# Two-layer block: rotary attention with int8 FFN, thresholded attention with gated FFN

A Trainium2 kernel in Tile, and a series of changes to it. Each change is traced through the code, then its result is given.

The main loop takes fifteen trips `at`, two per batch but one for the last batch; the trips project queries, keys and values from `xnT[b]` for later trips, score 32-row blocks causally, soften them with a maximum subtracted, and weigh the values. TensorE fills eight single-bank PSUM tiles, ScalarE evicts and exponentiates, VectorE masks, reduces and transposes 32 by 32 blocks, GpSimd divides and adds, and the sync queue moves data. Inputs are normalised ahead of their use through the single "x" slot and the two "big" slots, stored to `xn_far`, and their absolute maximum in `amax` gives the scale of the int8 product. A tail finishes the attention and then runs the second layer batch by batch, reusing earlier tiles through views. The loop and the tail are traced under `tc.manual_schedule()`; semaphores from tracked tile accesses and slot releases order the engines and DMAs against one another.

## The inputs

The reference program's inputs, by name, type and shape:

~~~text
L0_attn_x: float32 [8, 512, 256]
L0_attn_Wq: float32 [256, 1024]
L0_attn_bq: float32 [1024]
L0_attn_Wk: float32 [256, 1024]
L0_attn_bk: float32 [1024]
L0_attn_Wv: float32 [256, 1024]
L0_attn_bv: float32 [1024]
L0_attn_Wo: float32 [1024, 256]
L0_attn_bo: float32 [256]
L0_ffn_weight_int8: int8 [256, 256]
L0_ffn_weight_scale: float32 [256, 1]
L0_ffn_bias: float32 [256]
L1_attn_compare_left: float32 [256, 64]
L1_attn_compare_right: float32 [256, 64]
L1_attn_threshold: float32 [1]
L1_attn_gate_bias: float32 [1]
L1_ffn_W_r: float32 [256, 256]
L1_ffn_W_k: float32 [256, 256]
L1_ffn_W_v: float32 [256, 256]
L1_ffn_mu_r: float32 [256]
L1_ffn_mu_k: float32 [256]
~~~

## The kernel

This version passes the check below.

~~~python
from contextlib import ExitStack
import concourse.bass as bass
import concourse.tile as tile
from concourse import mybir
from concourse.masks import make_causal_mask, make_identity
from concourse._compat import with_exitstack
F32 = mybir.dt.float32
BF16 = mybir.dt.bfloat16
I8 = mybir.dt.int8
AF = mybir.ActivationFunctionType
ALU = mybir.AluOpType
AX = mybir.AxisListType
PSUM = bass.MemoryType.PSUM
P = 128
B, S, D = 8, 512, 256
H, L = 16, 64
NT = S // P
NK = D // P
NG = H // 4
NP = H // 2
KC = 64
WARM = 13
LN_EPS = 1e-5
Q_EPS = 1e-5
MASKED = -8e9
BIG = 3.0e38
Q = 32
NH = NP // 4
UNITS = ((15,), (14, 0), (13, 1), (12, 2), (11, 3), (10, 4), (9, 5), (8, 6), (7,))
RUNS = (UNITS[0:2], UNITS[2:4], UNITS[4:6], UNITS[6:8], UNITS[8:9])
PLACE = {i: n for n, i in enumerate(i for us in UNITS for i in us)}
BIAS = 2 * S
TURNS = BIAS + 3 * NP
ROUND = 12582912.0
@with_exitstack
def two_layers(
    ctx: ExitStack, tc, x, turns, Wq, Wk, Wv, Wo, w8, rows, sides, second, gates, out,
):
    nc = tc.nc
    const = ctx.enter_context(tc.tile_pool(name="const", bufs=1))
    big = ctx.enter_context(tc.tile_pool(name="big", bufs=2))
    small = ctx.enter_context(tc.tile_pool(name="small", bufs=8))
    xpool = ctx.enter_context(tc.tile_pool(name="xpool", bufs=1))
    far = ctx.enter_context(tc.tile_pool(name="far", bufs=1, space=bass.MemoryType.DRAM))
    ps = ctx.enter_context(tc.tile_pool(name="ps", bufs=8, space=PSUM))
    def bank(name):
        return ps.tile([P, S], F32, tag="b", name=name)
    def whole(name, columns=S):
        t = big.tile([P, NK * (S + 1)], F32, tag="big", name=name)
        return t[:, : NK * columns].rearrange("p (k n) -> p k n", k=NK)
    def tokens(b):
        return x[b].rearrange("(t p) c -> p t c", p=P)
    def output_tile(name):
        return xpool.tile([P, NT, D], F32, tag="x1", name=name, bufs=3)
    x1_far = [far.tile([P, NT * D], F32, name=f"x1f_{b}") for b in range(B - 1)]
    xn_far = [far.tile([P, NK * S], F32, name=f"xnf_{b}") for b in range(B)]
    def load_x(b, parts=1):
        t = xpool.tile([P, NT, D], F32, tag="x", name=f"x_{b}")
        for h in range(parts):
            rows = slice(h * NT // parts, (h + 1) * NT // parts)
            nc.sync.dma_start(t[:, rows, :], tokens(b)[:, rows, :])
        return t
    cs = const.tile([P, TURNS], F32, name="cs")
    wqkv = [const.tile([P, NG, NK, 4 * L], F32, name=f"w{n}") for n in "qkv"]
    def load_group(which, g, n=1):
        nc.sync.dma_start(wqkv[which][:, g : g + n], (Wq, Wk, Wv)[which][:, g : g + n])
    x_next = [load_x(0, 2)]
    load_group(0, 0)
    load_group(1, 0)
    nc.sync.dma_start(cs, turns)
    load_group(0, 1)
    load_group(1, 1)
    load_group(2, 0, 2)
    ident = const.tile([P, P], F32, name="ident")
    make_identity(nc, ident)
    warm = bank("warm")
    for _ in range(WARM):
        nc.tensor.matmul(warm[:, :P], ident, ident, start=True, stop=True)
    cmask = const.tile([P, S], F32, name="cmask")
    nc.gpsimd.memset(cmask, 0.0)
    for j in range(4):
        own = cmask[j * Q : j * Q + Q, S - Q :]
        nc.gpsimd.affine_select(
            out=own, in_=own, compare_op=ALU.is_ge, fill=MASKED, base=0,
            pattern=[[-1, Q]], channel_multiplier=1,
        )
    mhalf = const.tile([P, NT], F32, name="mhalf")
    nc.gpsimd.memset(mhalf, -0.5)
    crl = const.tile([P, NK, 2 * KC], F32, name="crl")
    w2 = wqkv[1].rearrange("p g k n -> p (g k n)")[:, : 3 * NK * D].rearrange(
        "p (j k n) -> p j k n", j=3, k=NK
    )
    gs = const.tile([P, 2 * NK + 2], F32, name="gs")
    nmus = const.tile([P, 2 * NK], F32, name="nmus")
    tg = gs[:, 2 * NK :]
    w8b = const.tile([P, NK, D], BF16, name="w8b")
    rw = const.tile([P, 3, D], F32, name="rw")
    bob = rw[:, 1, :]
    xs = const.tile([P, 2], F32, name="xs")
    def load_second():
        nc.scalar.dma_start(crl, sides.rearrange("(k p) n -> p k n", p=P))
        nc.scalar.dma_start(gs, gates)
    def spread_second():
        nc.vector.tensor_scalar(crl[:, :, :KC], crl[:, :, :KC], 1.0 / D**0.5, None, ALU.mult)
        nc.vector.tensor_scalar(nmus, gs[:, : 2 * NK], -1.0, 1.0, ALU.mult, ALU.add)
    def statistics(src, name, parts=1):
        st = small.tile([P, NT, 6], F32, tag="st", name=f"st_{name}", bufs=2)
        mv = small.tile([P, NT, 2], F32, tag="mv", name=f"mv_{name}", bufs=2)
        ve = small.tile([P, NT], F32, tag="ve", name=f"ve_{name}", bufs=2)
        rstd = small.tile([P, NT], F32, tag="rstd", name=f"rstd_{name}", bufs=2)
        for h in range(parts):
            rows = slice(h * NT // parts, (h + 1) * NT // parts)
            for t in range(NT)[rows]:
                nc.vector.bn_stats(st[:, t, :], src[:, t, :])
            for t in range(NT)[rows]:
                nc.vector.bn_aggr(mv[:, t, :], st[:, t, :])
            nc.vector.tensor_scalar(ve[:, rows], mv[:, rows, 1], LN_EPS, None, ALU.add)
            nc.gpsimd.tensor_tensor(rstd[:, rows], ve[:, rows], mhalf[:, rows], ALU.pow)
        return mv, rstd
    def normalise(src, dst, stats):
        mv, rstd = stats
        for t in range(NT):
            nc.vector.tensor_scalar(
                dst[:, t, :], src[:, t, :], mv[:, t, 0:1], rstd[:, t : t + 1],
                ALU.subtract, ALU.mult,
            )
    x1s = {}
    def fetch_output(b, dst):
        x1s[b] = dst
        nc.sync.dma_start(dst.rearrange("p t n -> p (t n)"), x1_far[b])
    def fetch_input(b, r):
        nc.sync.dma_start(r.rearrange("p a n -> p (a n)"), xn_far[b])
        return r
    def quantise(b, r, xq):
        r = r.rearrange("p a n -> p (a n)")
        xq_ = xq.rearrange("p k n -> p (k n)")
        nc.gpsimd.tensor_scalar(r, r, xs[:, 1:2], ROUND, ALU.mult, ALU.add)
        nc.gpsimd.tensor_scalar(xq_, r, -ROUND, -128.0, ALU.add, ALU.max)
        nc.gpsimd.tensor_scalar(xq_, xq_, 127.0, 127.0, ALU.min, ALU.min)
    def clip(r, xq):
        r = r.rearrange("p a n -> p (a n)")
        xq_ = xq.rearrange("p k n -> p (k n)")
        nc.vector.tensor_scalar(xq_, r, -ROUND, -128.0, ALU.add, ALU.max)
        nc.vector.tensor_scalar(xq_, xq_, 127.0, 127.0, ALU.min, ALU.min)
    def add_quantised(b, half, xq, u):
        rows = slice(2 * half, 2 * half + 2)
        acc = bank(f"acc_{b}_{half}").rearrange("p (j n) -> p j n", j=2)
        for j in range(2):
            tok = bass.ts(2 * half + j, P)
            for k in range(NK):
                nc.tensor.matmul(
                    acc[:, j, :], xq[:, k, tok], w8b[:, k, :], start=(k == 0), stop=(k == NK - 1)
                )
        u = u.rearrange("p (j n) -> p j n", j=2)
        for j in range(2):
            nc.vector.scalar_tensor_tensor(
                u[:, j, :], acc[:, j, :], xs[:, 0:1], rw[:, 0, :], ALU.mult, ALU.mult
            )
        nc.gpsimd.tensor_tensor(x1s[b][:, rows, :], x1s[b][:, rows, :], u, ALU.add)
    xns, xts, mixed, lr, pcs, sums = {}, {}, {}, {}, {}, {}
    def norm(b, dst):
        xns[b] = dst
        stats = statistics(x1s[b], f"b{b}")
        return lambda: normalise(x1s[b], dst, stats)
    def turn_input(b, dst):
        nc.vector.memset(dst[:, :, 0:1], 0.0)
        for k in range(NK):
            pb = bank(f"pyt_{b}_{k}")
            for t in range(NT):
                nc.tensor.transpose(
                    pb[:, bass.ts(t, P)], xns[b][:, t, bass.ts(k, P)], ident
                )
            nc.scalar.copy(dst[:, k, 1:], pb)
        xts[b] = dst
    def sides_of(b, one, two):
        pb = bank(f"plr_{b}")
        for k in range(NK):
            nc.tensor.matmul(
                pb, crl[:, k, :], xts[b][:, k, 1:], start=(k == 0), stop=(k == NK - 1)
            )
        nc.scalar.copy(one, pb)
        nc.sync.dma_start(two[:KC, :], one[KC:, :])
        nc.sync.dma_start(two[KC:, :], one[:KC, :])
        lr[b] = one, two
    first_sides = wqkv[0].rearrange("p g k n -> p (g k n)")[:, : 2 * S].rearrange(
        "p (t s) -> p t s", t=2
    )
    with ExitStack() as c0:
        c0.enter_context(tc.manual_schedule())
        def pool(name, bufs, **kw):
            return c0.enter_context(tc.tile_pool(name=name, bufs=bufs, **kw))
        work = pool("work", 1)
        qk = pool("qk", 4)
        prob = pool("prob", 4)
        attp = pool("att", 4)
        away = pool("away", 2, space=bass.MemoryType.DRAM)
        def line(name):
            return work.tile([P, S], F32, tag="w", name=name, bufs=2)
        wo = work.tile([P, NP, D], F32, name="wo")
        rest = {}
        def load_rest():
            rest[0] = work.tile([P, NK, D // 4], mybir.dt.int32, tag="xq", name="w8i")
            for dst, src in (
                (wo, Wo.rearrange("(c p) n -> p c n", p=P)),
                (rest[0], w8.rearrange("(k p) n -> p k n", p=P)),
                (rw, rows.to_broadcast([P, 3 * D]).rearrange("p (r n) -> p r n", r=3)),
            ):
                nc.scalar.dma_start(dst, src)
        def spread_rest():
            nc.vector.tensor_copy(w8b, rest.pop(0).bitcast(I8))
            nc.gpsimd.tensor_tensor(bob, bob, rw[:, 2, :], ALU.add)
        xnT = {}
        amax = work.tile([P, B], F32, name="amax")
        normed, seen = {}, {}
        def look_at(b):
            xt = x_next.pop(0)
            seen[b] = xt, statistics(xt, f"a{b}", parts=2 if b == 0 else 1)
        def prepare(b):
            xt, stats = seen.pop(b)
            normalise(xt, xt, stats)
            normed[b] = xt
            nc.vector.tensor_reduce(
                amax[:, b : b + 1], xt, AX.XY, ALU.max, apply_absolute_value=True
            )
        def transpose_x(b):
            xn = normed.pop(b)
            xnT[b] = whole(f"xnT_{b}")
            for k in range(NK):
                pb = bank(f"pxt_{b}_{k}")
                for t in range(NT):
                    nc.tensor.transpose(
                        pb[:, bass.ts(t, P)], xn[:, t, bass.ts(k, P)], ident
                    )
                nc.scalar.copy(xnT[b][:, k, :], pb)
            nc.sync.dma_start(xn_far[b], xnT[b].rearrange("p k n -> p (k n)"))
        spread = {}
        def greatest():
            m = small.tile([P, 1], F32, tag="m", name="m", bufs=1)
            nc.vector.tensor_reduce(m, amax, AX.X, ALU.max)
            spread[0] = line("mm")[:, :P]
            nc.vector.tensor_copy(spread[0], m.to_broadcast([P, P]))
        def scale_of_x():
            pb = bank("pmax")
            nc.tensor.transpose(pb[:, :P], spread.pop(0), ident)
            g = small.tile([P, 1], F32, tag="g", name="g", bufs=1)
            nc.vector.tensor_reduce(g, pb[:, :P], AX.X, ALU.max)
            nc.vector.tensor_scalar(xs[:, 0:1], g, 1.0 / 127.0, Q_EPS, ALU.mult, ALU.max)
            nc.vector.reciprocal(xs[:, 1:2], xs[:, 0:1])
        atts = {}
        def fetch(b):
            x1s[b] = output_tile(f"x1_{b}")
            nc.sync.dma_start(x1s[b], tokens(b))
        def add_biases(b):
            for t in range(NT):
                nc.gpsimd.tensor_tensor(x1s[b][:, t, :], x1s[b][:, t, :], bob, ALU.add)
        products = {}
        def output_product(at, half):
            pw = bank(f"pw_{at}_{half}").rearrange("p (j n) -> p j n", j=2)
            for j in range(2):
                tok = bass.ts(2 * half + j, P)
                for p in range(4):
                    nc.tensor.matmul(
                        pw[:, j, :], atts[at, p][:, tok], wo[:, 4 * (at % NH) + p, :],
                        start=(p == 0), stop=(p == 3),
                    )
            products[at, half] = pw
        def add_output(at, half):
            b, g = divmod(at, NH)
            rows = slice(2 * half, 2 * half + 2)
            nc.vector.tensor_tensor(
                x1s[b][:, rows, :], products.pop((at, half)), x1s[b][:, rows, :], ALU.add
            )
            if g == NH - 1 and half == 1 and b < B - 1:
                nc.sync.dma_start(x1_far[b], x1s[b].rearrange("p t n -> p (t n)"))
        def finish(at):
            for half in range(2):
                output_product(at, half)
                add_output(at, half)
        heads_of, vs = {}, {}
        evicted, stores = {}, {}
        def project_qk(at, which):
            b, g = divmod(at, NG)
            w = wqkv[which]
            l, y = (
                work.tile([P, 2, S], F32, tag=tag, name=f"{tag}_{at}_{which}", bufs=2) for tag in "ly"
            )
            for t in range(2):
                pb = bank(f"pq_{at}_{which}_{t}")
                for k in range(NK):
                    nc.tensor.matmul(
                        pb, w[:, g, k, bass.ts(t, P)], xnT[b][:, k, :],
                        start=(k == 0), stop=(k == NK - 1),
                    )
                bias = BIAS + which * NP + 2 * g + t
                nc.scalar.activation(l[:, t, :], pb, AF.Identity, bias=cs[:, bias : bias + 1])
            for n in range(4):
                nc.sync.dma_start(y[bass.ts(n ^ 1, Q)], l[bass.ts(n, Q)])
            evicted[at, which] = l, y
        def turn_qk(at, which):
            l, y = evicted.pop((at, which))
            h = qk.tile([P, 2, S], F32, tag=f"h{which}", name=f"h_{at}_{which}")
            for dst, src, table in ((h, l, cs[:, :S]), (y, y, cs[:, S : 2 * S])):
                nc.vector.tensor_tensor(
                    dst, src, table[:, None, :].to_broadcast([P, 2, S]), ALU.mult
                )
            nc.gpsimd.tensor_tensor(h, h, y, ALU.add)
            heads_of[at, which] = h
        def project_v(at):
            b, g = divmod(at, NH)
            stores[at] = away.tile([4, P, NT * P], F32, tag="v", name=f"va_{at}")
            for half in range(2):
                v = work.tile([P, 4, 2, P], F32, tag="v", name=f"v_{at}_{half}", bufs=2)
                for j in range(2):
                    pb = bank(f"pv_{at}_{half}_{j}")
                    for k in range(NK):
                        nc.tensor.matmul(
                            pb.rearrange("p (g n) -> p g n", g=2),
                            xnT[b][:, k, bass.ts(2 * half + j, P)],
                            wqkv[2][:, 2 * g : 2 * g + 2, k, :],
                            start=(k == 0), stop=(k == NK - 1),
                        )
                    nc.scalar.copy(v[:, :, j, :], pb.rearrange("p (r n) -> p r n", r=4))
                nc.sync.dma_start(
                    stores[at][:, :, half * 2 * P : half * 2 * P + 2 * P].rearrange("r p n -> p r n"),
                    v.rearrange("p r t n -> p r (t n)"),
                )
        def load_v(at):
            there = stores.pop(at)
            vs[at] = work.tile([P, 4, NT, P], F32, tag="vr", name=f"vr_{at}")
            for j in range(4):
                nc.sync.dma_start(
                    vs[at][j * Q : j * Q + Q].rearrange("p c t n -> p c (t n)"),
                    there[j].rearrange("(c k) n -> k c n", c=4),
                )
        scored, chances, turned, sums_of, weighed = {}, {}, {}, {}, {}
        def scores(at, run):
            for us in RUNS[run]:
                banks = [bank(f"sc_{at}_{us[0]}_{e}") for e in range(2)]
                col = 0
                for i in us:
                    n = Q * (i + 1)
                    scored[at, i] = [b[:, col : col + n] for b in banks]
                    for j in range(4):
                        q, k = (heads_of[2 * at + j // 2, which] for which in range(2))
                        for e in range(2):
                            rows = slice(e * L, e * L + L)
                            nc.tensor.matmul(
                                scored[at, i][e][j * Q : j * Q + Q, :],
                                q[rows, j % 2, bass.ts(i, Q)], k[rows, j % 2, :n],
                                start=True, stop=True,
                            )
                    col += n
        def soften(at, run):
            if at not in sums_of:
                sums_of[at] = [
                    small.tile([P, 2 * len(PLACE)], F32, tag=f"{n}16", name=f"{n}_{at}", bufs=2)
                    for n in ("nm", "sm", "rs")
                ]
            nm, sm, _ = sums_of[at]
            for us in RUNS[run]:
                if (at, run) == (last, 0):
                    p = qk.tile([P, 2, S], F32, tag="h0", name=f"p_{at}_{us[0]}")
                else:
                    p = prob.tile([P, 2, S], F32, tag="p", name=f"p_{at}_{us[0]}")
                col = 0
                for i in us:
                    n = Q * (i + 1)
                    chances[at, i] = p[:, :, col : col + n]
                    for e, sc in enumerate(scored.pop((at, i))):
                        c = 2 * PLACE[i] + e
                        nc.vector.tensor_tensor_reduce(
                            p[:, e, col : col + n], sc, cmask[:, S - n :], -1.0 / L**0.5, BIG,
                            ALU.add, ALU.min, nm[:, c : c + 1],
                        )
                        nc.scalar.activation(
                            p[:, e, col : col + n], p[:, e, col : col + n], AF.Exp,
                            bias=nm[:, c : c + 1], scale=-1.0, accum_out=sm[:, c : c + 1],
                        )
                    col += n
        def divide(at, run):
            _, sm, rs = sums_of[at]
            for us in RUNS[run]:
                first = 2 * PLACE[us[0]]
                which = slice(first, first + 2 * len(us))
                nc.vector.reciprocal(rs[:, which], sm[:, which])
                for i in us:
                    for e in range(2):
                        c = 2 * PLACE[i] + e
                        p = chances[at, i][:, e, :]
                        nc.gpsimd.tensor_scalar(p, p, rs[:, c : c + 1], 1.0, ALU.mult, ALU.mult)
        def pitch(c):
            return NT * 4 - 4 * c - 1
        def turn(at, run):
            if at not in turned:
                turned[at] = [
                    prob.tile([P, 2, 4 * pitch(c) + 1, Q], F32, tag=f"t{c}", name=f"t_{at}_{c}", bufs=1)
                    for c in range(NT)
                ]
            for i in (i for us in RUNS[run] for i in us):
                p = chances.pop((at, i))
                for c in range(i // 4 + 1):
                    n = min(4, i + 1 - 4 * c)
                    at_ = i - 4 * c
                    nc.vector.transpose(
                        turned[at][c][:, :, at_ : at_ + (n - 1) * pitch(c) + 1 : pitch(c), :],
                        p[:, :, c * P : c * P + n * Q].rearrange("p e (c n) -> p e c n", n=Q),
                    )
        def weigh(at):
            t = turned.pop(at)
            banks = [bank(f"av_{at}_{j}") for j in range(4)]
            for i in range(S // Q):
                c, m = divmod(i, 4)
                for j in range(4):
                    rows = slice(j * Q, j * Q + Q)
                    for e in range(2):
                        nc.tensor.matmul(
                            banks[j][e * L : e * L + L, i * Q :],
                            vs[at][rows, m, c, bass.ts(e, L)],
                            t[c][rows, e, m * pitch(c) + m : m * pitch(c) + NT * 4 - 4 * c, :],
                            start=(i == 0), stop=(i == S // Q - 1),
                        )
            weighed[at] = banks
        def keep_weighed(at):
            g = at % NH
            for j, av in enumerate(weighed.pop(at)):
                atts[at, j] = attp.tile([P, S], F32, tag="att", name=f"att_{at}_{j}")
                bv = BIAS + 2 * NP + 4 * g + j
                nc.scalar.activation(atts[at, j], av, AF.Identity, bias=cs[:, bv : bv + 1])
        cuts = {}
        def cut(pool_, shape, tag, n, length=NT * D):
            t = pool_.tile(shape, F32, tag=tag, name=f"cut_{tag}", bufs=1)
            axes = " ".join("abcd"[: len(shape) - 1])
            t = t.rearrange(f"p {axes} -> p ({axes})")
            cuts[tag] = [t[:, k * length : (k + 1) * length] for k in range(n)]
        def by_tokens(t):
            return t.rearrange("p (t n) -> p t n", t=NT)
        late = {}
        def fetch_late(b):
            if b < B - 1:
                tag, k = {2: ("vr", 0), 3: ("vr", 1), 4: ("t1", 0), 5: ("t1", 1), 6: ("t2", 0)}[b]
                fetch_output(b, by_tokens(cuts[tag][k]))
            if b > 2:
                late[b] = fetch_input(b, cuts["wo"][b % 2].rearrange("p (k n) -> p k n", k=NK))
        def round_late(b):
            r = late[b].rearrange("p a n -> p (a n)")
            nc.gpsimd.tensor_scalar(r, r, xs[:, 1:2], ROUND, ALU.mult, ALU.add)
        def clip_late(b):
            xq = work.tile([P, NK, S], BF16, tag="xq", name=f"xq_{b}")
            clip(late.pop(b), xq)
            return xq
        def complete(b, xq):
            for half in range(2):
                add_quantised(b, half, xq, line(f"u_{b}_{half}"))
        def mix_before(b, s):
            mx = work.tile([P, NK, S], F32, tag="yl"[s], name=f"mix_{b}_{s}", bufs=2)
            for k in range(NK):
                nc.scalar.activation(
                    mx[:, k, :], xts[b][:, k, :S], AF.Copy,
                    scale=nmus[:, s * NK + k : s * NK + k + 1],
                )
            mixed[b, s] = mx
        def mix_own(b, s):
            mx = mixed[b, s]
            for k in range(NK):
                nc.vector.scalar_tensor_tensor(
                    mx[:, k, :], xts[b][:, k, 1:], gs[:, s * NK + k : s * NK + k + 1], mx[:, k, :],
                    ALU.mult, ALU.add,
                )
        def compare(b):
            one, two = lr.pop(b)
            es = [qk.tile([P, 2, S], F32, tag="h0", name=f"e_{b}_{n}") for n in range(2)]
            nm = small.tile([P, NT], F32, tag="nm4", name=f"nm4_{b}", bufs=2)
            nb = small.tile([P, NT], F32, tag="nb4", name=f"nb4_{b}", bufs=2)
            sm = small.tile([P, NT], F32, tag="sm4", name=f"sm4_{b}", bufs=2)
            rs = small.tile([P, NT], F32, tag="rs4", name=f"rs4_{b}", bufs=2)
            cs_ = [bank(f"c_{b}_{i}") for i in range(NT)]
            for i in range(NT):
                left, right = (one, two) if i % 2 == 0 else (two, one)
                rows = slice(i % 2 * KC, i % 2 * KC + KC)
                nc.tensor.matmul(
                    cs_[i], left[rows, bass.ts(i, P)], right[rows, :], start=True, stop=True
                )
            for i, c in enumerate(cs_):
                nc.vector.tensor_reduce(nm[:, i : i + 1], c, AX.X, ALU.max, negate=True)
                if i % 2:
                    two_ = slice(i - 1, i + 1)
                    nc.vector.tensor_scalar(
                        nb[:, two_], nm[:, two_], tg[:, 1:2], tg[:, 1:2], ALU.subtract, ALU.add
                    )
            for i, c in enumerate(cs_):
                e = es[i // 2][:, i % 2, :]
                nc.scalar.activation(
                    e, c, AF.Exp, bias=nb[:, i : i + 1], accum_out=sm[:, i : i + 1]
                )
                nc.vector.scalar_tensor_tensor(
                    e, c, tg[:, 0:1], e, ALU.is_gt, ALU.mult
                )
            nc.vector.reciprocal(rs, sm)
            pcs[b], sums[b] = es, rs
        def key(b):
            xk = mixed.pop((b, 1))
            kk = prob.tile([P, NK, S], F32, tag="p", name=f"kk_{b}")
            for m in range(NK):
                pb = bank(f"pk_{b}_{m}")
                for k in range(NK):
                    nc.tensor.matmul(
                        pb, w2[:, 1, k, bass.ts(m, P)], xk[:, k, :],
                        start=(k == 0), stop=(k == NK - 1),
                    )
                nc.scalar.activation(kk[:, m, :], pb, AF.Relu)
                nc.gpsimd.tensor_tensor(kk[:, m, :], kk[:, m, :], kk[:, m, :], ALU.mult)
            return kk
        def gate(b):
            xr = mixed.pop((b, 0))
            r = prob.tile([P, NT, D], F32, tag="p", name=f"gate_{b}")
            for half in range(2):
                pb = bank(f"pg_{b}_{half}").rearrange("p (j n) -> p j n", j=2)
                for j in range(2):
                    for k in range(NK):
                        nc.tensor.matmul(
                            pb[:, j, :], xr[:, k, bass.ts(2 * half + j, P)], w2[:, 0, k, :],
                            start=(k == 0), stop=(k == NK - 1),
                        )
                nc.scalar.activation(r[:, 2 * half : 2 * half + 2, :], pb, AF.Sigmoid)
            return r
        def value(b, half, r, kk):
            rows = slice(2 * half, 2 * half + 2)
            pb = bank(f"pvv_{b}_{half}").rearrange("p (j n) -> p j n", j=2)
            for j in range(2):
                for k in range(NK):
                    nc.tensor.matmul(
                        pb[:, j, :], kk[:, k, bass.ts(2 * half + j, P)], w2[:, 2, k, :],
                        start=(k == 0), stop=(k == NK - 1),
                    )
            nc.vector.tensor_tensor(r[:, rows, :], pb, r[:, rows, :], ALU.mult)
            nc.gpsimd.tensor_tensor(r[:, rows, :], r[:, rows, :], x1s[b][:, rows, :], ALU.add)
        def turn_chances(b):
            es = pcs.pop(b)
            pt = [qk.tile([P, 2, NT, P], F32, tag="h1", name=f"ptc_{b}_{n}") for n in range(2)]
            for i in range(NT):
                tr = bank(f"trc_{b}_{i}").rearrange("p (m n) -> p m n", m=NT)
                for m in range(NT):
                    nc.tensor.transpose(tr[:, m, :], es[i // 2][:, i % 2, bass.ts(m, P)], ident)
                if i % 2 == 0:
                    nc.scalar.copy(pt[i // 2][:, i % 2], tr)
                else:
                    nc.vector.tensor_copy(pt[i // 2][:, i % 2], tr)
            return pt
        def end(b, ats, pt, r, y):
            rs, xn = sums[b], xns[b]
            for at in ats:
                po = bank(f"po_{b}_{at}").rearrange("p (j n) -> p j n", j=2)
                for j in range(2):
                    for m in range(NT):
                        nc.tensor.matmul(
                            po[:, j, :], pt[at // 2][:, j, m, :], xn[:, m, :],
                            start=(m == 0), stop=(m == NT - 1),
                        )
                for j in range(2):
                    i = at + j
                    nc.vector.scalar_tensor_tensor(
                        y[:, i, :], po[:, j, :], rs[:, i : i + 1], r[:, i, :],
                        ALU.mult, ALU.add,
                    )
                    if b == B - 1:
                        nc.sync.dma_start(out[b].rearrange("(t p) c -> p t c", p=P)[:, i, :], y[:, i, :])
                if b < B - 1:
                    nc.sync.dma_start(
                        out[b].rearrange("(t p) c -> p t c", p=P)[:, at : at + 2, :], y[:, at : at + 2, :]
                    )
        last = B * NH - 1
        def project(at, which):
            for half in range(2):
                project_qk(2 * at + half, which)
        look_at(0)
        prepare(0)
        transpose_x(0)
        project_qk(0, 0)
        project_qk(0, 1)
        turn_qk(0, 0)
        project_qk(1, 0)
        turn_qk(0, 1)
        x_next.append(load_x(1))
        project_qk(1, 1)
        for which in (1, 0, 2):
            load_group(which, 2, 2)
        turn_qk(1, 0)
        project_v(0)
        turn_qk(1, 1)
        look_at(1)
        prepare(1)
        project_qk(2, 1)
        project_qk(2, 0)
        scores(0, 0)
        soften(0, 0)
        turn_qk(2, 1)
        divide(0, 0)
        project_qk(3, 1)
        load_v(0)
        load_rest()
        load_second()
        turn_qk(2, 0)
        project_qk(3, 0)
        scores(0, 1)
        soften(0, 1)
        turn(0, 0)
        divide(0, 1)
        for at in range(last):
            b, g = divmod(at, NH)
            two = at + 2 <= last
            if at >= 1:
                if g == 0 and b < B - 1:
                    fetch(b)
                if at in (last - 3, last - 2):
                    s_ = at - last + 3
                    fetch_output(s_, output_tile(f"x1e_{s_}"))
                    xnl = fetch_input(s_, work.tile([P, NK, S], F32, tag="xnl", name=f"xnl_{s_}"))
                scores(at, 0)
                turn(at - 1, 4)
                soften(at, 0)
                if at == last - 3:
                    scale_of_x()
                weigh(at - 1)
                keep_weighed(at - 1)
                turn_qk(2 * at + 2, 1)
                load_v(at)
                divide(at, 0)
                turn_qk(2 * at + 3, 1)
                if at == last - 2:
                    first_norm = norm(0, xpool.tile([P, NT, D], F32, tag="x", name="yn_0"))
                scores(at, 1)
                soften(at, 1)
                turn(at, 0)
            if g == 1 and b + 2 < B:
                look_at(b + 2)
            if at >= 1:
                divide(at, 1)
                project(at + 1, 0)
            elif at == 0:
                project_v(1)
            if at in (last - 3, last - 2):
                xq = work.tile([P, NK, S], BF16, tag="xq", name=f"xq_{s_}")
                quantise(s_, xnl, xq)
            if at == 0:
                turn_qk(3, 1)
            scores(at, 2)
            soften(at, 2)
            if at >= 1:
                turn_qk(2 * at + 2, 0)
            turn(at, 1)
            divide(at, 2)
            if g == 1 and b + 2 < B:
                prepare(b + 2)
            if at == last - 1:
                turn_qk(2 * at + 3, 0)
            if at >= 1:
                project_v(at + 1)
            else:
                transpose_x(1)
                x_next.append(load_x(2))
            if at == last - 1:
                break
            scores(at, 3)
            soften(at, 3)
            turn_qk(2 * at + 3, 0)
            turn(at, 2)
            divide(at, 3)
            if g == 0 and 1 <= b < B - 1:
                transpose_x(b + 1)
                if b + 2 < B:
                    x_next.append(load_x(b + 2))
            if at in (last - 3, last - 2):
                for half in range(2):
                    add_quantised(s_, half, xq, line(f"u_{s_}_{half}"))
            if 1 <= at < last - 1:
                finish(at - 1)
            if at == last - 2:
                first_norm()
            scores(at, 4)
            soften(at, 4)
            turn(at, 3)
            if two:
                project(at + 2, 1)
            divide(at, 4)
            if at == 0:
                spread_rest()
                spread_second()
                fetch(0)
            if g == 0 and b < B - 1:
                add_biases(b)
            if at == last - 4:
                greatest()
        at = last
        scores(at - 1, 3)
        soften(at - 1, 3)
        nc.sync.dma_start(w2, second.rearrange("j (k p) n -> p j k n", p=P))
        turn(at - 1, 2)
        divide(at - 1, 3)
        scores(at - 1, 4)
        soften(at - 1, 4)
        output_product(at - 2, 0)
        scores(at, 0)
        soften(at, 0)
        add_output(at - 2, 0)
        divide(at - 1, 4)
        output_product(at - 2, 1)
        turn_input(0, whole("yt_0", S + 1))
        for s in (1, 0):
            mix_before(0, s)
        turn(at - 1, 3)
        turn(at - 1, 4)
        add_output(at - 2, 1)
        fetch(B - 1)
        late[2] = fetch_input(2, work.tile([P, NK, S], F32, tag="xnl", name="xnl_2"))
        divide(at, 0)
        scores(at, 1)
        soften(at, 1)
        weigh(at - 1)
        for s in (1, 0):
            mix_own(0, s)
        stats_1 = statistics(x1s[1], "b1")
        divide(at, 1)
        keep_weighed(at - 1)
        load_v(at)
        add_biases(B - 1)
        turn(at, 0)
        scores(at, 2)
        soften(at, 2)
        sides_of(0, first_sides[:, 0, :], first_sides[:, 1, :])
        turn(at, 1)
        divide(at, 2)
        scores(at, 3)
        soften(at, 3)
        for half in range(2):
            output_product(at - 1, half)
        turn(at, 2)
        divide(at, 3)
        for half in range(2):
            add_output(at - 1, half)
        scores(at, 4)
        soften(at, 4)
        turn(at, 3)
        divide(at, 4)
        kk = key(0)
        turn(at, 4)
        r = gate(0)
        round_late(2)
        weigh(at)
        xq = clip_late(2)
        keep_weighed(at)
        cut(work, [P, 4, NT, P], "vr", 2)
        fetch_late(2)
        cut(prob, [P, 2, 4 * pitch(0) + 1, Q], "t0", 3)
        xns[1] = by_tokens(cuts["t0"][1])
        normalise(x1s[1], xns[1], stats_1)
        for half in range(2):
            value(0, half, r, kk)
        compare(0)
        finish(at)
        for b in range(B):
            if b == 0:
                cut(prob, [P, 2, 4 * pitch(1) + 1, Q], "t1", 2)
                cut(prob, [P, 2, 4 * pitch(2) + 1, Q], "t2", 1)
                cut(work, [P, NP, D], "wo", 2)
            if b + 3 < B:
                fetch_late(b + 3)
            if b > 0:
                compare(b)
                kk = key(b)
            if b + 1 < B:
                turn_input(b + 1, whole(f"yt_{b + 1}", S + 1))
            if b > 0 and b + 2 < B:
                xq = clip_late(b + 2)
            if b == 0:
                pt = turn_chances(b)
            elif b + 1 < B:
                mix_before(b + 1, 1)
                mix_own(b + 1, 1)
            if b > 0:
                r = gate(b)
            if b + 1 < B:
                sides_of(
                    b + 1, *(attp.tile([P, S], F32, tag="att", name=f"lr_{b + 1}_{n}") for n in range(2))
                )
            if b == 0:
                mix_before(1, 1)
                mix_own(1, 1)
            if b + 1 < B:
                mix_before(b + 1, 0)
            if b > 0:
                for half in range(2):
                    value(b, half, r, kk)
            if b + 3 < B:
                round_late(b + 3)
            if b > 0:
                pt = turn_chances(b)
            if b + 2 < B:
                complete(b + 2, xq)
            if b + 1 < B:
                mix_own(b + 1, 0)
            y = work.tile([P, NT, D], F32, tag="v", name=f"y_{b}", bufs=2)
            end(b, (0,), pt, r, y)
            if b + 2 < B:
                normal = norm(b + 2, by_tokens(cuts["t0"][(b + 2) % 3]))
            end(b, (2,), pt, r, y)
            if b + 2 < B:
                normal()
def _layouts(i):
    import numpy as np
    def groups(a):
        return np.asarray(a).reshape(NK, P, NG, 4 * L).transpose(1, 2, 0, 3)
    def heads(a, n):
        return np.asarray(a).reshape(n, H, L // 2, 2).transpose(0, 1, 3, 2).reshape(n, H * L)
    def cols(a):
        return np.asarray(a).reshape(-1, P).T
    def side(names, axis):
        return np.concatenate([np.asarray(i[n]) for n in names], axis=axis)
    angle = np.arange(S, dtype=np.float32)[None, :] * (
        np.float32(1.0)
        / np.float32(10000.0) ** (np.float32(2.0) * np.arange(L // 2, dtype=np.float32) / np.float32(L))
    )[:, None]
    return {
        "x": i["L0_attn_x"],
        "turns": np.concatenate(
            [np.tile(np.cos(angle), (4, 1)),
             np.tile(np.concatenate([-np.sin(angle), np.sin(angle)]), (2, 1)),
             cols(heads(i["L0_attn_bq"], 1)), cols(heads(i["L0_attn_bk"], 1)), cols(i["L0_attn_bv"])],
            axis=1,
        ),
        "Wq": groups(heads(i["L0_attn_Wq"], D)), "Wk": groups(heads(i["L0_attn_Wk"], D)),
        "Wv": groups(i["L0_attn_Wv"]), "Wo": i["L0_attn_Wo"],
        "w8": np.ascontiguousarray(np.asarray(i["L0_ffn_weight_int8"]).T).view(np.int32),
        "rows": np.concatenate(
            [np.asarray(i[n]).reshape(1, D) for n in ("L0_ffn_weight_scale", "L0_ffn_bias", "L0_attn_bo")],
            axis=1,
        ),
        "sides": side(("L1_attn_compare_left", "L1_attn_compare_right"), 1),
        "second": np.stack([np.asarray(i[f"L1_ffn_W_{n}"]).T for n in "rkv"]),
        "gates": np.concatenate(
            [cols(i["L1_ffn_mu_r"]), cols(i["L1_ffn_mu_k"]),
             np.tile(side(("L1_attn_threshold", "L1_attn_gate_bias"), 0).reshape(1, 2), (P, 1))],
            axis=1,
        ),
    }
def kernel(**inputs):
    import numpy as np
    import concourse.bacc as bacc
    from concourse.bass_utils import run_bass_kernel_spmd
    nc = bacc.Bacc("TRN2", target_bir_lowering=False, num_devices=1)
    arrays, args = {}, []
    for name, a in _layouts(inputs).items():
        a = np.ascontiguousarray(a)
        arrays[f"in_{name}"] = a
        args.append(
            nc.dram_tensor(f"in_{name}", a.shape, mybir.dt.from_np(a.dtype), kind="ExternalInput").ap()
        )
    args.append(nc.dram_tensor("out_0", (B, S, D), F32, kind="ExternalOutput").ap())
    with tile.TileContext(nc) as tc:
        two_layers(tc, *args)
    r = run_bass_kernel_spmd(nc, [arrays], core_ids=[0])
    return r.results[0]["out_0"]
~~~

## The check

Each version is built for the chip and then run in the instruction-level simulator with its race detector on. The run must end, and the outputs must be finite and agree with the reference within bounds. A version can fail by a data race (a PSUM bank conflict among them), a semaphore race, a deadlock, NaN or inf, wrong values, a read of memory that it has not written, or a refusal by the build. The simulator fills memory that was never written with NaN and refuses most reads of bytes that still belong to an earlier tile. Tile gives a tile its slot at its first write; tiles of one tag take their slots in the order in which the code first writes them, while other ready work may be reordered; a deadlock over slots is found when the kernel is built.

## Change 1, to the kernel above

~~~diff
--- before.py
+++ after.py
@@ -34,7 +34,7 @@
 ROUND = 12582912.0
 @with_exitstack
 def two_layers(
-    ctx: ExitStack, tc, x, turns, Wq, Wk, Wv, Wo, w8, rows, sides, second, gates, out,
+    ctx: ExitStack, tc, x, xt, turns, Wq, Wk, Wv, Wo, w8, rows, sides, second, gates, out,
 ):
     nc = tc.nc
     const = ctx.enter_context(tc.tile_pool(name="const", bufs=1))
@@ -54,6 +54,7 @@
         return xpool.tile([P, NT, D], F32, tag="x1", name=name, bufs=3)
     x1_far = [far.tile([P, NT * D], F32, name=f"x1f_{b}") for b in range(B - 1)]
     xn_far = [far.tile([P, NK * S], F32, name=f"xnf_{b}") for b in range(B)]
+    stats_far = [far.tile([1, 2 * S], F32, name=f"sf_{b}") for b in range(B)]
     def load_x(b, parts=1):
         t = xpool.tile([P, NT, D], F32, tag="x", name=f"x_{b}")
         for h in range(parts):
@@ -222,6 +223,8 @@
             nc.vector.tensor_reduce(
                 amax[:, b : b + 1], xt, AX.XY, ALU.max, apply_absolute_value=True
             )
+        def keep_input(b):
+            nc.sync.dma_start(xn_far[b], xnT[b].rearrange("p k n -> p (k n)"))
         def transpose_x(b):
             xn = normed.pop(b)
             xnT[b] = whole(f"xnT_{b}")
@@ -232,7 +235,30 @@
                         pb[:, bass.ts(t, P)], xn[:, t, bass.ts(k, P)], ident
                     )
                 nc.scalar.copy(xnT[b][:, k, :], pb)
-            nc.sync.dma_start(xn_far[b], xnT[b].rearrange("p k n -> p (k n)"))
+            keep_input(b)
+        def send_statistics(b):
+            for n, t in enumerate((seen[b][1][0][:, :, 0], seen[b][1][1])):
+                nc.sync.dma_start(
+                    stats_far[b][0, n * S : n * S + S].rearrange("(t p) -> p t", p=P), t
+                )
+        def load_turned(b):
+            xnT[b] = whole(f"xnT_{b}")
+            nc.sync.dma_start(xnT[b].rearrange("p k n -> p (k n)"), xt[b])
+        def spread_statistics(b):
+            seen[b] = xpool.tile([P, 2, S], F32, tag="x", name=f"stats_{b}")
+            nc.sync.dma_start(
+                seen[b].rearrange("p r n -> p (r n)"), stats_far[b].to_broadcast([P, 2 * S])
+            )
+        def prepare_turned(b):
+            t = seen.pop(b)
+            for n, op in enumerate((ALU.subtract, ALU.mult)):
+                nc.vector.tensor_tensor(
+                    xnT[b], xnT[b], t[:, n, None, :].to_broadcast([P, NK, S]), op
+                )
+            nc.vector.tensor_reduce(
+                amax[:, b : b + 1], xnT[b], AX.XY, ALU.max, apply_absolute_value=True
+            )
+            keep_input(b)
         spread = {}
         def greatest():
             m = small.tile([P, 1], F32, tag="m", name="m", bufs=1)
@@ -650,7 +676,7 @@
             turn(at, 1)
             divide(at, 2)
             if g == 1 and b + 2 < B:
-                prepare(b + 2)
+                send_statistics(b + 2)
             if at == last - 1:
                 turn_qk(2 * at + 3, 0)
             if at >= 1:
@@ -665,10 +691,11 @@
             turn_qk(2 * at + 3, 0)
             turn(at, 2)
             divide(at, 3)
-            if g == 0 and 1 <= b < B - 1:
-                transpose_x(b + 1)
-                if b + 2 < B:
-                    x_next.append(load_x(b + 2))
+            if g == 0 and 1 <= b and b + 2 < B:
+                x_next.append(load_x(b + 2))
+            if g == 1 and b + 2 < B:
+                load_turned(b + 2)
+                spread_statistics(b + 2)
             if at in (last - 3, last - 2):
                 for half in range(2):
                     add_quantised(s_, half, xq, line(f"u_{s_}_{half}"))
@@ -821,6 +848,7 @@
     )[:, None]
     return {
         "x": i["L0_attn_x"],
+        "xt": np.asarray(i["L0_attn_x"]).reshape(B, S, NK, P).transpose(0, 3, 2, 1).reshape(B, P, NK * S),
         "turns": np.concatenate(
             [np.tile(np.cos(angle), (4, 1)),
              np.tile(np.concatenate([-np.sin(angle), np.sin(angle)]), (2, 1)),
~~~

The change sends row statistics of later batches to stats_far, loads their inputs already transposed from a new array xt, and defines prepare_turned, replacing the calls of prepare(b + 2) and transpose_x(b + 1) in the main loop. Two things are to be checked: whether xnT[b] holds normalised values when project_qk and project_v read it, and whether every column of amax and every xn_far[b] is written before greatest and fetch_input read them.

`load_turned(b + 2)` fills xnT of batches 2 to 7 from `xt[b]`, which `_layouts` makes from the raw "L0_attn_x" by reshape and transpose. In that layout the subtraction and the multiplication stand in `prepare_turned`, whose name occurs only at its definition. `project_qk` and `project_v` therefore multiply raw inputs for six batches. Those values are finite and wrong, and count only when the outputs are compared.

`amax` is written one column at a time, by `prepare` and by `prepare_turned`. The calls are `prepare(0)` and `prepare(1)`; the loop's former call is now `send_statistics(b + 2)`. At `at == last - 4`, trip 11, `nc.vector.tensor_reduce(m, amax, AX.X, ALU.max)` reads all 8 columns, and columns 2 to 7 were never written.

`xn_far[2]` to `xn_far[7]` lack their store as well, since `keep_input` is reached for batches 0 and 1 only. That is met later: xnl_2 takes the one "xnl" slot after `quantise` of xnl_1, which reads `xs`, and `xs` derives from `greatest`. The run stops at the read of `amax`.

Verdict: it reads memory that it has not written, or goes out of bounds.

Result: the version read memory that it had not written, or went out of bounds.

~~~text
RuntimeError: Attempt to read data for sbuf tensor amax_166 (id: 21) accessed memory that's partially uninitialized
~~~

## Change 2, to the kernel above

~~~diff
--- before.py
+++ after.py
@@ -34,7 +34,7 @@
 ROUND = 12582912.0
 @with_exitstack
 def two_layers(
-    ctx: ExitStack, tc, x, turns, Wq, Wk, Wv, Wo, w8, rows, sides, second, gates, out,
+    ctx: ExitStack, tc, x, xt, turns, Wq, Wk, Wv, Wo, w8, rows, sides, second, gates, out,
 ):
     nc = tc.nc
     const = ctx.enter_context(tc.tile_pool(name="const", bufs=1))
@@ -54,6 +54,7 @@
         return xpool.tile([P, NT, D], F32, tag="x1", name=name, bufs=3)
     x1_far = [far.tile([P, NT * D], F32, name=f"x1f_{b}") for b in range(B - 1)]
     xn_far = [far.tile([P, NK * S], F32, name=f"xnf_{b}") for b in range(B)]
+    stats_far = [far.tile([1, 2 * S], F32, name=f"sf_{b}") for b in range(B)]
     def load_x(b, parts=1):
         t = xpool.tile([P, NT, D], F32, tag="x", name=f"x_{b}")
         for h in range(parts):
@@ -222,6 +223,8 @@
             nc.vector.tensor_reduce(
                 amax[:, b : b + 1], xt, AX.XY, ALU.max, apply_absolute_value=True
             )
+        def keep_input(b):
+            nc.sync.dma_start(xn_far[b], xnT[b].rearrange("p k n -> p (k n)"))
         def transpose_x(b):
             xn = normed.pop(b)
             xnT[b] = whole(f"xnT_{b}")
@@ -232,7 +235,30 @@
                         pb[:, bass.ts(t, P)], xn[:, t, bass.ts(k, P)], ident
                     )
                 nc.scalar.copy(xnT[b][:, k, :], pb)
-            nc.sync.dma_start(xn_far[b], xnT[b].rearrange("p k n -> p (k n)"))
+            keep_input(b)
+        def send_statistics(b):
+            for n, t in enumerate((seen[b][1][0][:, :, 0], seen[b][1][1])):
+                nc.sync.dma_start(
+                    stats_far[b][0, n * S : n * S + S].rearrange("(t p) -> p t", p=P), t
+                )
+        def load_turned(b):
+            xnT[b] = whole(f"xnT_{b}")
+            nc.sync.dma_start(xnT[b].rearrange("p k n -> p (k n)"), xt[b])
+        def spread_statistics(b):
+            seen[b] = xpool.tile([P, 2, S], F32, tag="x", name=f"stats_{b}")
+            nc.sync.dma_start(
+                seen[b].rearrange("p r n -> p (r n)"), stats_far[b].to_broadcast([P, 2 * S])
+            )
+        def prepare_turned(b):
+            t = seen.pop(b)
+            for n, op in enumerate((ALU.subtract, ALU.mult)):
+                nc.vector.tensor_tensor(
+                    xnT[b], xnT[b], t[:, n, None, :].to_broadcast([P, NK, S]), op
+                )
+            nc.vector.tensor_reduce(
+                amax[:, b : b + 1], xnT[b], AX.XY, ALU.max, apply_absolute_value=True
+            )
+            keep_input(b)
         spread = {}
         def greatest():
             m = small.tile([P, 1], F32, tag="m", name="m", bufs=1)
@@ -650,7 +676,7 @@
             turn(at, 1)
             divide(at, 2)
             if g == 1 and b + 2 < B:
-                prepare(b + 2)
+                send_statistics(b + 2)
             if at == last - 1:
                 turn_qk(2 * at + 3, 0)
             if at >= 1:
@@ -665,10 +691,11 @@
             turn_qk(2 * at + 3, 0)
             turn(at, 2)
             divide(at, 3)
-            if g == 0 and 1 <= b < B - 1:
-                transpose_x(b + 1)
-                if b + 2 < B:
-                    x_next.append(load_x(b + 2))
+            if g == 0 and 1 <= b and b + 2 < B:
+                x_next.append(load_x(b + 2))
+            if g == 1 and b + 2 < B:
+                load_turned(b + 2)
+                spread_statistics(b + 2)
             if at in (last - 3, last - 2):
                 for half in range(2):
                     add_quantised(s_, half, xq, line(f"u_{s_}_{half}"))
@@ -682,6 +709,8 @@
             if two:
                 project(at + 2, 1)
             divide(at, 4)
+            if g == 1 and b + 2 < B:
+                prepare_turned(b + 2)
             if at == 0:
                 spread_rest()
                 spread_second()
@@ -821,6 +850,7 @@
     )[:, None]
     return {
         "x": i["L0_attn_x"],
+        "xt": np.asarray(i["L0_attn_x"]).reshape(B, S, NK, P).transpose(0, 3, 2, 1).reshape(B, P, NK * S),
         "turns": np.concatenate(
             [np.tile(np.cos(angle), (4, 1)),
              np.tile(np.concatenate([-np.sin(angle), np.sin(angle)]), (2, 1)),
~~~

The change loads later batches already transposed from a new array xt, passes their row statistics through stats_far, and normalises them in prepare_turned instead of calling prepare and transpose_x. Two things are to be checked: whether the token order of stats_far[b] after broadcast matches the columns of xnT[b], and whether the single "x" slot passes between the x_ and stats_ tiles with every reader finished first.

`tokens(b)` puts token t*128 + p at partition p, row t, so its mean is in `mv` at (p, t, 0) and its factor in `rstd` at (p, t). `send_statistics` stores both through `rearrange("(t p) -> p t", p=P)`: the mean at offset t*128 + p, the factor 512 further on. `spread_statistics` reads that DRAM tile after both stores and copies the row to 128 partitions. `_layouts` transposes `xt` to batch, channel, half, token, so column s of `xnT[b][:, k, :]` is token s, and `t[:, n, None, :]` meets it column for column.

Tag "x" has one slot. On trip 2b + 1 `look_at(b + 2)` issues the only reads of that x_ tile, four `bn_stats`, and the stats_ tile is first written after them. `prepare_turned(b + 2)` ends the same trip with the reads of stats_; `load_x(b + 3)` stands on the next trip. The last pair, x_7 and stats_7, falls on trip 11, with `prepare_turned(7)` ahead of `greatest()`. yn_0 is first written on trip 13. No "x" tile is read after its successor is due. `load_turned(b + 2)` refills the "big" slot of xnT_b, whose last projections stand on trip 2b or earlier, and the first projection of batch b + 2 stands on trip 2b + 2, after `prepare_turned(b + 2)`.

Verdict: it passes the check.

Result: the version passed the check.

## Change 3, to the kernel above

~~~diff
--- before.py
+++ after.py
@@ -627,7 +627,7 @@
                 divide(at, 0)
                 turn_qk(2 * at + 3, 1)
                 if at == last - 2:
-                    first_norm = norm(0, xpool.tile([P, NT, D], F32, tag="x", name="yn_0"))
+                    first_norm = norm(0, whole("yn_0").rearrange("p k (t n) -> p (k t) n", n=D))
                 scores(at, 1)
                 soften(at, 1)
                 turn(at, 0)
~~~

The change places the layer-two normalised tile yn_0 in a reshaped "big" tile from whole instead of in the "x" slot of xpool. Two things are to be checked: whether yt_0 and yt_1 can each obtain one of the two "big" slots while yn_0 is held until end(0), and whether yn_0's first write comes after the last read of the xnT tile whose slot it takes.

Tag "big" has two slots, and a new tile takes whichever is free. yn_0 is read by `turn_input(0, ...)` and last by `end(0, (2,), ...)`. yt_0 is first written in the tail; the other slot's holder, xnT_7, has its last readers, `project(15, 0)` and `project_v(15)`, on trip 14. yt_1 is first written in trip b = 0 of the final loop, ahead of `end(0, ...)`. All readers of yt_0, namely `mix_before(0, s)`, `mix_own(0, s)` and `sides_of(0, ...)`, are issued before that loop and none needs yt_1. So yt_1 takes yt_0's slot while yn_0 keeps its own, and yt_2 is written in trip b = 1, after `end(0, ...)`.

The view holds 2 x 512 floats regrouped as 4 x 256, the shape `normalise` writes. Its first write is `first_norm()` on trip 13. xnT_6 is stored to `xn_far[6]` on trip 10 and last read on trip 12, by `project_qk(27, 0)` and `project_v(13)`. `project(15, 1)` on trip 13 still reads xnT_7, in the other slot. The write waits for xnT_6's matmuls, which depend on nothing in yn_0.

Verdict: it passes the check.

Result: the version passed the check.
